# Sharing the low-half subtraction of the group norm between GpSimd and the Vector engine, with a second progress semaphore

A Trainium2 kernel in raw Bass, reviewed for correctness before it was run.

## The reference

~~~python
import numpy as np
import jax
import jax.numpy as jnp
def _softmax(x, axis=-1):
    return jax.nn.softmax(x, axis=axis)
def _gelu(x):
    return jax.nn.gelu(x, approximate=True)
def _silu(x):
    return jax.nn.silu(x)
def _sigmoid(x):
    return jax.nn.sigmoid(x)
def _layernorm(x, axis=-1, eps=1e-05):
    m = jnp.mean(x, axis=axis, keepdims=True)
    v = jnp.var(x, axis=axis, keepdims=True)
    return (x - m) / jnp.sqrt(v + eps)
def _scatter_add(tgt, idx, src, axis=0):
    return tgt.at[idx].add(src)
def _segment_sum(src, seg, n):
    return jax.ops.segment_sum(src, seg, n)
kernel_name = 'mk_conv_preact_d2_conv_nhwc768_r2_1bedc6'
def setup_inputs(seed: int=0):
    np.random.seed(seed)
    _w = jnp.asarray
    def _rec_inputs():
        import jax
        import jax.numpy as jnp
        _gk = jax.random.key(seed)
        x = -0.0005058 + 1 * jax.random.normal(jax.random.fold_in(_gk, 1), (2, 48, 48, 384), jnp.float32)
        return x
    x = _rec_inputs()
    def _L0_conv_setup():
        import jax, jax.numpy as jnp
        import numpy as np
        D_MODEL = 384
        D_HEAD = 32
        N_HEADS = D_MODEL // D_HEAD
        KERNEL = 7
        NEG_INF = -1e+30
        def make_neighbourhood_mask(kernel_h, kernel_w, canvas_h, canvas_w):
            h_ramp = jnp.arange(canvas_h)
            w_ramp = jnp.arange(canvas_w)
            h_pos, w_pos = jnp.meshgrid(h_ramp, w_ramp, indexing='ij')
            start_h = jnp.clip(h_pos - kernel_h // 2, 0, canvas_h - kernel_h)[..., None, None]
            end_h = start_h + kernel_h
            start_w = jnp.clip(w_pos - kernel_w // 2, 0, canvas_w - kernel_w)[..., None, None]
            end_w = start_w + kernel_w
            h_range = h_ramp.reshape(1, 1, canvas_h, 1)
            w_range = w_ramp.reshape(1, 1, 1, canvas_w)
            mask = (h_range >= start_h) & (h_range < end_h) & (w_range >= start_w) & (w_range < end_w)
            return mask.reshape(canvas_h * canvas_w, canvas_h * canvas_w)
        key = jax.random.key(seed)
        k1, k2, k3, k4, k5, k6 = jax.random.split(key, 6)
        x = jax.random.normal(k1, (2, 48, 48, D_MODEL), dtype=jnp.float32)
        registers = jax.random.normal(k2, (16, D_MODEL), dtype=jnp.float32)
        scale = 1.0 / np.sqrt(D_MODEL)
        qkv_w = jax.random.normal(k3, (3 * D_MODEL, D_MODEL), dtype=jnp.float32) * scale
        qkv_b = jax.random.normal(k4, (3 * D_MODEL,), dtype=jnp.float32) * 0.01
        out_w = jax.random.normal(k5, (D_MODEL, D_MODEL), dtype=jnp.float32) * scale
        out_b = jax.random.normal(k6, (D_MODEL,), dtype=jnp.float32) * 0.01
        return {'x': x, 'registers': registers, 'qkv_w': qkv_w, 'qkv_b': qkv_b, 'out_w': out_w, 'out_b': out_b}
    _L0_conv_all = _L0_conv_setup()
    _L0_conv_in = {k: v for k, v in _L0_conv_all.items() if k in ('registers', 'qkv_w', 'qkv_b', 'out_w', 'out_b')}
    del _L0_conv_all
    def _L1_conv_setup():
        import jax, jax.numpy as jnp
        import numpy as np
        B, H, W, C = (32, 32, 32, 384)
        E = 4
        TOPK = 2
        HD = int(C * 0.25)
        key = jax.random.key(seed)
        ks = jax.random.split(key, 7)
        x = jax.random.normal(ks[0], (B, H, W, C), dtype=jnp.float32)
        router_w = jax.random.normal(ks[1], (E, C), dtype=jnp.float32) * 0.02
        router_b = jnp.zeros((E,), dtype=jnp.float32)
        fc1_w = jax.random.normal(ks[2], (E, HD, C), dtype=jnp.float32) * (1.0 / np.sqrt(C))
        fc1_b = jax.random.normal(ks[3], (E, HD), dtype=jnp.float32) * 0.01
        fc2_w = jax.random.normal(ks[4], (E, C, HD), dtype=jnp.float32) * (1.0 / np.sqrt(HD))
        fc2_b = jax.random.normal(ks[5], (E, C), dtype=jnp.float32) * 0.01
        return {'x': x, 'router_w': router_w, 'router_b': router_b, 'fc1_w': fc1_w, 'fc1_b': fc1_b, 'fc2_w': fc2_w, 'fc2_b': fc2_b}
    _L1_conv_all = _L1_conv_setup()
    _L1_conv_in = {k: v for k, v in _L1_conv_all.items() if k in ('router_w', 'router_b', 'fc1_w', 'fc1_b', 'fc2_w', 'fc2_b')}
    del _L1_conv_all
    return {'x': x, 'L0_conv_registers': _L0_conv_in['registers'], 'L0_conv_qkv_w': _L0_conv_in['qkv_w'], 'L0_conv_qkv_b': _L0_conv_in['qkv_b'], 'L0_conv_out_w': _L0_conv_in['out_w'], 'L0_conv_out_b': _L0_conv_in['out_b'], 'L1_conv_router_w': _L1_conv_in['router_w'], 'L1_conv_router_b': _L1_conv_in['router_b'], 'L1_conv_fc1_w': _L1_conv_in['fc1_w'], 'L1_conv_fc1_b': _L1_conv_in['fc1_b'], 'L1_conv_fc2_w': _L1_conv_in['fc2_w'], 'L1_conv_fc2_b': _L1_conv_in['fc2_b']}
def reference(x, L0_conv_registers, L0_conv_qkv_w, L0_conv_qkv_b, L0_conv_out_w, L0_conv_out_b, L1_conv_router_w, L1_conv_router_b, L1_conv_fc1_w, L1_conv_fc1_b, L1_conv_fc2_w, L1_conv_fc2_b):
    import jax
    import jax.numpy as jnp
    def _L0_conv_ref(x, registers, qkv_w, qkv_b, out_w, out_b):
        import jax, jax.numpy as jnp
        import numpy as np
        D_MODEL = 384
        D_HEAD = 32
        N_HEADS = D_MODEL // D_HEAD
        KERNEL = 7
        NEG_INF = -1e+30
        def make_neighbourhood_mask(kernel_h, kernel_w, canvas_h, canvas_w):
            h_ramp = jnp.arange(canvas_h)
            w_ramp = jnp.arange(canvas_w)
            h_pos, w_pos = jnp.meshgrid(h_ramp, w_ramp, indexing='ij')
            start_h = jnp.clip(h_pos - kernel_h // 2, 0, canvas_h - kernel_h)[..., None, None]
            end_h = start_h + kernel_h
            start_w = jnp.clip(w_pos - kernel_w // 2, 0, canvas_w - kernel_w)[..., None, None]
            end_w = start_w + kernel_w
            h_range = h_ramp.reshape(1, 1, canvas_h, 1)
            w_range = w_ramp.reshape(1, 1, 1, canvas_w)
            mask = (h_range >= start_h) & (h_range < end_h) & (w_range >= start_w) & (w_range < end_w)
            return mask.reshape(canvas_h * canvas_w, canvas_h * canvas_w)
        n, h, w, _ = x.shape
        nh, e = (N_HEADS, D_HEAD)
        s = h * w
        r = registers.shape[0]
        qkv = x @ qkv_w.T + qkv_b
        qkv = qkv.reshape(n, h, w, 3, nh, e)
        qkv = qkv.transpose(3, 0, 4, 1, 2, 5).reshape(3, n, nh, s, e)
        q, k, v = (qkv[0], qkv[1], qkv[2])
        reg_kv = registers @ qkv_w[D_MODEL:].T + qkv_b[D_MODEL:]
        reg_kv = reg_kv.reshape(r, 2, nh, e).transpose(1, 2, 0, 3)
        reg_k = jnp.broadcast_to(reg_kv[0][None], (n, nh, r, e))
        reg_v = jnp.broadcast_to(reg_kv[1][None], (n, nh, r, e))
        k_cat = jnp.concatenate([k, reg_k], axis=-2)
        v_cat = jnp.concatenate([v, reg_v], axis=-2)
        mask = make_neighbourhood_mask(KERNEL, KERNEL, h, w)
        mask_cat = jnp.concatenate([mask, jnp.ones((s, r), dtype=bool)], axis=-1)
        scale = 1.0 / jnp.sqrt(jnp.asarray(e, dtype=x.dtype))
        scores = jnp.einsum('bnqe,bnke->bnqk', q, k_cat) * scale
        scores = jnp.where(mask_cat[None, None], scores, NEG_INF)
        attn = jax.nn.softmax(scores, axis=-1)
        o = jnp.einsum('bnqk,bnke->bnqe', attn, v_cat)
        o = o.transpose(0, 2, 1, 3).reshape(n, h, w, nh * e)
        return o @ out_w.T + out_b
    def _L1_conv_ref(x, router_w, router_b, fc1_w, fc1_b, fc2_w, fc2_b):
        import jax, jax.numpy as jnp
        import numpy as np
        B, H, W, C = (32, 32, 32, 384)
        E = 4
        TOPK = 2
        HD = int(C * 0.25)
        b, h, w, c = x.shape
        xt = x.reshape(b, h * w, c)
        logits = jnp.einsum('bsc,ec->bse', xt, router_w) + router_b
        probs = jax.nn.softmax(logits, axis=-1)
        topk_w, topk_idx = jax.lax.top_k(probs, TOPK)
        topk_w = topk_w / (jnp.sum(topk_w, axis=-1, keepdims=True) + 1e-08)
        combine = jnp.sum(jax.nn.one_hot(topk_idx, E, dtype=xt.dtype) * topk_w[..., None], axis=-2)
        hmid = jax.nn.gelu(jnp.einsum('bsc,ehc->bseh', xt, fc1_w) + fc1_b, approximate=False)
        hw = hmid * combine[..., None]
        out = jnp.einsum('bseh,ech->bsc', hw, fc2_w)
        out = out + jnp.einsum('bse,ec->bsc', combine, fc2_b)
        return out.reshape(b, h, w, c)
    def _gn(v, G=32, eps=1e-05):
        B_, H_, W_, C_ = v.shape
        g = v.reshape(B_, H_, W_, G, C_ // G)
        m = jnp.mean(g, axis=(1, 2, 4), keepdims=True)
        s = jnp.var(g, axis=(1, 2, 4), keepdims=True)
        return ((g - m) / jnp.sqrt(s + eps)).reshape(v.shape)
    def _ln_c(v, eps=1e-06):
        m = jnp.mean(v, axis=-1, keepdims=True)
        s = jnp.var(v, axis=-1, keepdims=True)
        return (v - m) / jnp.sqrt(s + eps)
    def _ln_t(v, eps=1e-05):
        m = jnp.mean(v, axis=-1, keepdims=True)
        s = jnp.var(v, axis=-1, keepdims=True)
        return (v - m) / jnp.sqrt(s + eps)
    def _to_tokens(v):
        B_, H_, W_, C_ = v.shape
        return v.reshape(B_, H_ * W_, C_)
    def _from_tokens(t, like):
        return t.reshape(like.shape)
    x = x + _L0_conv_ref(_gn(x), L0_conv_registers, L0_conv_qkv_w, L0_conv_qkv_b, L0_conv_out_w, L0_conv_out_b)
    x = x + _L1_conv_ref(_gn(x), L1_conv_router_w, L1_conv_router_b, L1_conv_fc1_w, L1_conv_fc1_b, L1_conv_fc2_w, L1_conv_fc2_b)
    return x
_drawn_inputs = setup_inputs
def setup_inputs(seed=0):
    import zlib
    import numpy as np
    out = dict(_drawn_inputs(seed))
    spreads = {'L1_conv_router_b': (0.0, 0.1)}
    factors = {'L0_conv_qkv_b': 2.865, 'L1_conv_fc1_b': 8.0, 'L1_conv_fc2_b': 8.0}
    for name, (base, spread) in spreads.items():
        noise = np.random.default_rng([zlib.crc32(name.encode()), seed]).standard_normal(out[name].shape)
        drawn = base * np.exp(spread * noise) if base else spread * noise
        out[name] = jnp.asarray(drawn.astype(out[name].dtype))
    for name, factor in factors.items():
        out[name] = (out[name] * factor).astype(out[name].dtype)
    return out
~~~

## The kernel before

This version passed the check below.

Parts that the change does not touch are left out, as marked.

~~~python
import concourse.bass as bass
import concourse.mybir as mybir
from contextlib import ExitStack
F32, F16, BF16, U16 = mybir.dt.float32, mybir.dt.float16, mybir.dt.bfloat16, mybir.dt.uint16
ALU, ACT = mybir.AluOpType, mybir.ActivationFunctionType
AX = mybir.AxisListType.X
IMAGES, H, W, C = 2, 48, 48, 384
N = H * W
P = 128
KC = C // P
HEADS, DH = 4, 32
REGS = 16
WIN = 7
TR, TC = 8, 16
STRIPS, TPS = H // TR, W // TC
TILES = STRIPS * TPS
SN = TPS * P
RR, RC = TR + WIN - 1, TC + WIN - 1
RK = RR * RC
KEYS = RK + REGS
ROWS = (5, 5, 4)
LEN = (5 * RC, 5 * RC, 4 * RC + REGS)
AT = (0, 5 * RC, 10 * RC)
GROUPS, EPS = 32, 1e-5
WS = 16.0
SCORE = DH ** -0.5 / WS ** 2
EXPERTS, HID = 4, 96
LAST0 = H - TR - 3
PADROWS = LAST0 + RR - H
KPAD = PADROWS * W
STAGES = IMAGES * KC
GCH = 2 * SN
GN_STEPS = KC * (N // GCH)
def build(nc, x, wqkv, wo, fc1, fc2, rw, regs, qkb, bv, ob, fb1, fb2, rb, masks, gmat, ident, ident16, tri, pick, out):
    ctx = ExitStack()
    with ctx:
        sb = lambda name, shape, dt=F32: ctx.enter_context(nc.sbuf_tensor(name, shape, dt))
        sem = lambda name: ctx.enter_context(nc.semaphore(name))
        X = sb("X", [P, IMAGES * KC * N])
        XH = sb("XH", [P, IMAGES * 2 * KC * N], F16)
        QS = sb("QS", [P, HEADS * N], F16)
        KS = sb("KS", [P, HEADS * N + KPAD], F16)
        KRS = sb("KRS", [P, HEADS, KC, REGS], F16)
        WQ = sb("WQ", [P, 2, KC, 3 * C], F16)
        WO = sb("WO", [P, 2, KC, C], F16)
        OS = sb("OS", [P, 2 * N], F16)
        PT = sb("PT", [P, 2, HEADS, C])
        PR = sb("PR", [P, 2, KEYS])
        VR = sb("VR", [P, 2, 3, P])
        MK = sb("MK", [P, 2, TPS, KEYS], U16)
        O32 = sb("O32", [P, 2, P])
        RX = sb("RX", [P, 2, P])
        RB = sb("RB", [P, 2, P])
        ID = sb("ID", [P, P])
        QT = sb("QT", [P, 2, 2, SN], F16)
        KT = sb("KT", [P, 2, 2, SN], F16)
        VT = sb("VT", [P, 2, TPS, P])
        BV = sb("BV", [P, C])
        KR = sb("KR", [P, 2, KC, REGS], F16)
        RG = sb("RG", [P, 2, KC, REGS], F16)
        SM = sb("SM", [P, 116])
        ps = ctx.enter_context(nc.psum_tensor("ps", [P, 8, 512], F32))
# ... lines 63 to 77 left out
        ptf = PT[:, :, :, :].rearrange("p a h n -> p (a h n)")
        gtmp = OS[:, :].bitcast(F32).rearrange("p (t n) -> p t n", t=3)
        G = ptf[:, 2 * GCH:2 * GCH + KC * C].rearrange("p (k n) -> p k n", k=KC)
        st6 = O32[:, :, :].rearrange("p t n -> p (t n)")[:, 0:KC * STRIPS * 6].rearrange("p (c s e) -> p c s e", c=KC, e=6)
# ... lines 82 to 92 left out
        PICK = rest[:, C:2 * C]
        ID16 = rest[:, 2 * C:2 * C + P]
        HW = ptf.bitcast(F16)[:, 0:12 * SN].rearrange("p (a s k n) -> p a s k n", a=2, s=2, k=KC)
        k32 = KS[:, 0:4 * 2304].bitcast(F32)
        GE = k32[:, 0:2 * SN].rearrange("p (t n) -> p t n", t=2)
        HF = k32[:, 2 * SN:4 * SN].rearrange("p (t n) -> p t n", t=2)
        r32 = k32[:, 4 * SN:4 * SN + 1024]
        LG = r32[:, 0:72].rearrange("p (t e) -> p t e", e=EXPERTS)
        EX = r32[:, 72:144].rearrange("p (t e) -> p t e", e=EXPERTS)
        SE = r32[:, 144:216].rearrange("p (t e) -> p t e", e=EXPERTS)
        CB = r32[:, 216:288].rearrange("p (t e) -> p t e", e=EXPERTS)
        RK_ = r32[:, 288:360].rearrange("p (t e) -> p t e", e=EXPERTS)
        M1 = r32[:, 360:378]
        ZS = r32[:, 378:396]
        S2 = r32[:, 396:414]
        TRI = r32[:, 416:432].rearrange("p (i j) -> p i j", j=EXPERTS)
        GT = r32[:, 432:720].rearrange("p (t i j) -> p t i j", i=EXPERTS, j=EXPERTS)
        EQ = r32[:, 720:1008].rearrange("p (t i j) -> p t i j", i=EXPERTS, j=EXPERTS)
        ks16 = KS[:, 2 * (4 * SN + 1024):]
        CT = ks16[:, 0:N]
        CS = ks16[:, N:N + TILES * 96].rearrange("p (t n) -> p t n", t=TILES)
        vscr = nc.dram_tensor("vscr", [N + PADROWS * W, P], F32, kind="Internal").ap()
        vrscr = nc.dram_tensor("vrscr", [REGS, C], F32, kind="Internal").ap()
        qkscr = nc.dram_tensor("qkscr", [2, 2, P, N], F16, kind="Internal").ap()
        krscr = nc.dram_tensor("krscr", [2, P, KC * REGS], F16, kind="Internal").ap()
        v_rows = vscr.rearrange("(r c) d -> r c d", c=W)
        v_tiles = vscr[0:N, :].rearrange("(a r b c) d -> a b r c d", r=TR, b=TPS, c=TC)
        xs = lambda img, c, n0, n: X[:, bass.ds(img * (KC * N) + c * N + n0, n)]
        xh = lambda img, s, c, n0, n: XH[:, bass.ds(img * (2 * KC * N) + (s * KC + c) * N + n0, n)]
        S_BANK = lambda h: ps[:, h, :]
        T_BANK = lambda i: ps[:, 4 + i, :]
        O_BANK = lambda i: ps[:, 6 + i, :]
        names = """w_in wo_in r_in c_in b_in id_in whi wlo wohi wolo rhi rlo b16 kr_mm kr_hi kr_lo vr_mm vr_sb vr_out
            ob_add chain gn_st gn_mm gn_var gn_sd gn_par gn_hi gn_t gn_lo
            q_mm k_mm v_mm q_hi k_hi q_lo k_lo v_sb q_in k_in kr_out krs_in vreg_in m_inner m_first m_next m_last pv norm ohi osplit rinv rx rbs op_mm op_done
            f_in fhi flo b2_in b2z b2s moe_in lg_mm ex_in ex_out comb csz cs_hi ct_mm cb_mm ct_sb kpad vpad c2_in
            h_mm ge hf hh hl y_mm y_done y_out""".split()
        s = {n: sem(n) for n in names}
        x_in = [[sem(f"x_in{i}{c}") for c in range(KC)] for i in range(IMAGES)]
        q_out, k_out, v_out, v_in = ([sem(f"{n}{i}") for i in (0, 1)] for n in ("q_out", "k_out", "v_out", "v_in"))
        s_mm, ttr, exd, trd, evd = ([sem(f"{n}{h}") for h in range(HEADS)] for n in ("s_mm", "ttr", "exd", "trd", "evd"))
        CREDIT = 2
        credited = [s[n] for n in ("q_lo", "k_lo", "v_sb", "pv", "norm", "osplit", "op_done", "ge", "hf", "hl",
                                   "y_done", "q_in", "k_in")] + [ttr[3]] + q_out + k_out + v_in + s_mm + exd + trd + evd
        gone = lambda n: n + 1
        done = lambda n: n + 1 + CREDIT
        start = lambda n: n + CREDIT
        V_START = 16
        Y_CREDIT = 2 * KC
        def counted(eng, sem, count, least=1):
            count = eng.to_reg(count)
            eng.wait_ge(sem, least)
            eng.wait_ge(sem, count)
        block = ctx.enter_context(nc.Block())
        def strip_walk(eng, st, body):
            t0, p0 = eng.snap(st * TILES), eng.snap(st * (TILES // 2))
            body(0, 0, t0, p0)
# ... lines 150 to 158 left out
        def expert_walk(eng, img, hidden, result, before_last=None):
            def both(i, m, prior):
                n0 = eng.snap(img * STRIPS + m * 2)
                hidden(i, n0 + i, m * 2 + i)
                if prior and result:
                    result(i - 1, n0 + (i - 1), m * 2 + (i - 1))
            both(0, 0, False)
            with eng.Fori(0, 2) as m:
# ... lines 167 to 181 left out
        def _(sp):
# ... lines 183 to 199 left out
            with sp.Fori(0, IMAGES) as img:
                with sp.Fori(0, KC) as g:
# ... lines 202 to 207 left out
                    for h in range(HEADS):
                        counted(sp, s_mm[h], st * TILES + CREDIT)
                    def pair(m):
                        use = sp.snap(st * (STRIPS // 2) + m)
                        sp.wait_ge(s["q_in"], use * 48 + CREDIT)
                        sp.wait_ge(s["k_in"], use * 48 + CREDIT)
                        for i in (0, 1):
                            n = sp.snap(st * STRIPS + m * 2 + i)
                            for q, (stage, name, full, moved) in enumerate(((QT, "q", q_out, s["q_lo"]), (KT, "k", k_out, s["k_lo"]))):
                                counted(sp, s[name + "_hi"], n + 1)
                                counted(sp, moved, done(n))
                                sp.dma_start(qkscr[q].rearrange("s p n -> p s n")[:, :, bass.ds(m * (2 * SN) + i * SN, SN)],
                                             stage[:, i, :, :]).then_inc(full[i], 16)
                        for q, (stack, full, name, parts) in enumerate(((QS, q_out, "q_in", (0, 0, 1)), (KS, k_out, "k_in", (0, 1, 0)))):
                            for i in (0, 1):
                                counted(sp, full[i], use * 16 + 16 + CREDIT, 16 + CREDIT)
                            for j, part in enumerate(parts):
                                sp.dma_start(stack[DH * j:DH * (j + 1), 0:HEADS * N].rearrange("d (h n) -> d h n", h=HEADS)[
# ... lines 226 to 250 left out
                    for i in (0, 1):
                        counted(sp, v_out[i], st * (3 * 48) + (2 * 48 + V_START), 2 * 48 + V_START)
                    for t in (0, 1):
                        region(t, 0, sp.snap(st * TILES))
                    pair(STRIPS // 2 - 1)
                    for i in (0, 1):
                        counted(sp, v_out[i], st * (3 * 48) + (3 * 48 + V_START), 3 * 48 + V_START)
                    strip_walk(sp, st, regions)
            sp.wait_ge(s_mm[3], STAGES * TILES + CREDIT)
# ... lines 260 to 264 left out
                sp.dma_start(dst, src).then_inc(s["moe_in"], 16)
            sp.dma_start(G2, gmat).then_inc(s["c2_in"], 16)
            with sp.Fori(0, IMAGES) as img:
                with sp.Fori(0, STRIPS) as a:
                    n = sp.snap(img * STRIPS + a)
                    sp.wait_ge(s["y_done"], n * KC + KC + CREDIT)
                    sp.dma_start(out[bass.ds(img, 1), :, :, bass.ds(a * SN, SN)].rearrange("i p k n -> (i p) k n"),
                                 x_strip(img, a)).then_inc(s["y_out"], 16)
            sp.wait_ge(s["y_out"], 16 * IMAGES * STRIPS)
        @block.gpsimd
        def _(pool):
            nc.gpsimd.memset(KS[:, HEADS * N:], 0.0).then_inc(s["kpad"], 1)
            for src, dst, name in ((gmat, G, "c_in"), (regs, rraw, "r_in"), (ident, ID[:, :], "id_in"), (bv.partition_broadcast(P), BV[:, :], "b_in"),
                                   (qkb, cols["qkb"], "b_in"), (ob, cols["ob"], "b_in"), (fb1, cols["fb1"], "b_in"),
                                   (rb.partition_broadcast(P), cols["rb"], "b_in")):
                pool.dma_start(dst, src).then_inc(s[name], 16)
            pool.wait_ge(s["kpad"], 1)
            half = KPAD // 2
            for i in (0, 1):
                pool.dma_start(vscr[N + half * i:N + half * (i + 1), :].rearrange("r d -> (r d)").rearrange("(p n) -> p n", p=P),
                               KS[:, HEADS * N:].bitcast(F32)).then_inc(v_out[i], 16)
            def low_halves(img, n):
                for i in range(GN_STEPS):
                    c, n0 = i % KC, i // KC * GCH
                    counted(pool, s["gn_t"], n * GN_STEPS + i + 1)
                    pool.wait_ge(s["gn_hi"], n * GN_STEPS + i + 1)
                    nc.gpsimd.tensor_tensor(xh(img, 1, c, n0, GCH), gtmp[:, i % 3, :], xh(img, 0, c, n0, GCH),
                                            ALU.subtract).then_inc(s["gn_lo"], 1)
            low_halves(0, 0)
            def attention(img, g):
                st = pool.snap(img * KC + g)
                for i in (0, 1):
                    counted(pool, v_in[i], st * (TILES // 2 * 48) + CREDIT)
                with pool.Fori(0, STRIPS // 2) as m:
                    for i in (0, 1):
                        n = pool.snap(st * STRIPS + m * 2 + i)
                        counted(pool, s["v_sb"], done(n))
                        for b in range(TPS):
                            pool.dma_start(v_tiles[bass.ds(m * 2 + i, 1), b].rearrange("a r c d -> (a r) c d"),
                                           VT[:, i, b, :]).then_inc(v_out[i], 16)
                with pool.If_eq(pool.to_reg(g), 1):
                    low_halves(pool.snap(1 - img), pool.snap(img + 1))
                    pool.wait_ge(s["gn_lo"], img * GN_STEPS + 2 * GN_STEPS)
                def split(t, n0, tile0):
                    counted(pool, s["norm"], done(tile0 + t))
                    hi, lo = OS[:, bass.ds(n0, P)], OS[:, bass.ds(n0 + N, P)]
                    nc.gpsimd.tensor_copy(hi, O32[:, t % 2, :]).then_inc(s["ohi"], 1)
                    pool.wait_ge(s["ohi"], tile0 + t + 1)
                    nc.gpsimd.tensor_tensor(lo, O32[:, t % 2, :], hi, ALU.subtract).then_inc(s["osplit"], 1)
                def step(i, m, tile0, pair0):
                    for b in range(TPS):
                        t = 3 * i + b
                        counted(pool, s["pv"], gone(tile0 + t))
                        counted(pool, s["rinv"], tile0 + t + 1)
                        nc.gpsimd.tensor_copy(RX[:, t % 2, :].rearrange("p (h d) -> p h d", h=HEADS),
                                              ri[:, t % 2, :].unsqueeze(2).broadcast_to([P, HEADS, DH])).then_inc(s["rx"], 1)
                        if t >= 2:
                            split(t - 2, pool.snap(m * (2 * SN) + (t - 2) * P), tile0)
                strip_walk(pool, st, step)
                for t in (TILES - 2, TILES - 1):
                    split(t, pool.snap(st * 0 + t * P), pool.snap(st * TILES))
            with pool.Fori(0, IMAGES) as img:
                with pool.Fori(0, KC) as g:
                    attention(img, g)
            pool.wait_ge(s_mm[3], STAGES * TILES + CREDIT)
            nc.gpsimd.memset(B2, 0.0).then_inc(s["b2z"], 1)
            nc.gpsimd.memset(CS, 0.0).then_inc(s["csz"], 1)
            low_halves(1, IMAGES + 1)
            with pool.Fori(0, IMAGES * STRIPS // 2) as m:
                for i in (0, 1):
                    for k in range(KC):
                        unit = pool.snap(m * (2 * KC) + (i * KC + k))
                        pool.wait_ge(s["hf"], done(unit))
                        pool.wait_ge(s["hh"], unit + 1)
                        nc.gpsimd.tensor_tensor(HW[:, i, 1, k, :], HF[:, (i * KC + k) % 2, :], HW[:, i, 0, k, :],
                                                ALU.subtract).then_inc(s["hl"], 1)
        @block.vector
        def _(dve):
            V = nc.vector
            for i, x_ in enumerate(credited):
                V.memset(cols["credit"][:, i:i + 1], 0.0).then_inc(x_, CREDIT)
            V.memset(cols["credit"][:, 42:43], 0.0).then_inc(s["y_mm"], Y_CREDIT)
            def chain(base):
                k = [0]
                def link(ins):
                    k[0] += 1
                    ins.then_inc(s["chain"], 1)
                    counted(dve, s["chain"], base + k[0])
                return link, k
            def statistics(img, n, link, first=False):
# ... lines 355 to 357 left out
                    for j in range(STRIPS):
                        last = V.bn_stats(st6[:, c, j, :], xs(img, c, j * SN, SN))
                link(last)
                for c in range(KC):
                    last = V.bn_aggr(mv[:, c, :], st6[:, c, :, :].rearrange("p s e -> p (s e)"))
                link(last)
                link(V.tensor_tensor(cols["sq"], mv[:, :, 0], mv[:, :, 0], ALU.mult))
                V.tensor_tensor(mv[:, :, 1], mv[:, :, 1], cols["sq"], ALU.add).then_inc(s["gn_st"], 1)
            def parameters(n, link):
                dve.wait_ge(s["gn_mm"], n + 1)
                link(V.tensor_copy(cols["gs"], ps[:, 7, 0:2 * KC]))
                link(V.tensor_tensor(cols["sq"], gs[:, :, 0], gs[:, :, 0], ALU.mult))
                V.scalar_tensor_tensor(out=cols["var"], in0=gs[:, :, 1], scalar=EPS, in1=cols["sq"],
                                       op0=ALU.add, op1=ALU.subtract).then_inc(s["gn_var"], 1)
                dve.wait_ge(s["gn_sd"], n + 1)
                link(V.reciprocal(cols["rstd"], cols["sd"]))
                V.scalar_tensor_tensor(out=cols["nb"], in0=gs[:, :, 0], scalar=-1.0, in1=cols["rstd"],
                                       op0=ALU.mult, op1=ALU.mult).then_inc(s["gn_par"], 1)
                dve.wait_ge(s["gn_par"], n + 1)
            def normalised(img, n, steps):
                for i in steps:
                    c, n0 = i % KC, i // KC * GCH
                    if not (isinstance(n, int) and n * GN_STEPS + i < 3):
                        counted(dve, s["gn_lo"], n * GN_STEPS + i - 2)
                    V.tensor_scalar(gtmp[:, i % 3, :], xs(img, c, n0, GCH), cols["rstd"][:, c:c + 1],
                                    cols["nb"][:, c:c + 1], ALU.mult, ALU.add).then_inc(s["gn_t"], 1)
            GN_LINKS = 6
            link, k = chain(0)
            statistics(0, 0, link, first=True)
            dve.wait_ge(s["r_in"], 16)
            dve.wait_ge(s["rhi"], 1)
            V.tensor_tensor(flat(RG, 1), rraw, flat(RG, 0), ALU.subtract).then_inc(s["rlo"], 1)
            dve.wait_ge(s["w_in"], 16)
            for j in range(KC):
                dve.wait_ge(s["whi"], j + 1)
                V.scalar_tensor_tensor(out=WQ[:, 1, j, :], in0=wraw[:, j * 3 * C:(j + 1) * 3 * C], scalar=WS, in1=WQ[:, 0, j, :],
                                       op0=ALU.mult, op1=ALU.subtract).then_inc(s["wlo"], 1)
            parameters(0, link)
            assert k[0] == GN_LINKS
            normalised(0, 0, range(GN_STEPS))
            dve.wait_ge(s["b_in"], 16 * 5)
            V.tensor_scalar(cols["qkb16"], cols["qkb"], WS, None, ALU.mult).then_inc(s["b16"], 1)
            dve.wait_ge(s["kr_hi"], 1)
            dve.wait_ge(s["b16"], 1)
            for g in range(KC):
                last = V.scalar_tensor_tensor(out=KR[:, 1, g, :], in0=ps[:, 6, REGS * g:REGS * (g + 1)],
                                              scalar=cols["qkb16"][:, KC + g:KC + g + 1], in1=KR[:, 0, g, :],
                                              op0=ALU.add, op1=ALU.subtract)
            last.then_inc(s["kr_lo"], 1)
            dve.wait_ge(s["vr_mm"], 1)
# ... lines 408 to 411 left out
            V.scalar_tensor_tensor(out=flat(WO, 1), in0=oraw, scalar=WS, in1=flat(WO, 0), op0=ALU.mult,
                                   op1=ALU.subtract).then_inc(s["wolo"], 1)
            def maxima(t, tile0, mask, heads):
                p = t % 2
                for h in heads:
                    counted(dve, s_mm[h], done(tile0 + t))
                    V.tensor_tensor_reduce(out=S_BANK(h)[:, 0:KEYS], in0=S_BANK(h)[:, 0:KEYS], in1=mask.bitcast(BF16),
                                           scale=-SCORE, scalar=3e38, op0=ALU.add, op1=ALU.min,
# ... lines 420 to 428 left out
            with dve.Fori(0, IMAGES) as img:
                with dve.Fori(0, KC) as g:
                    st = dve.snap(img * KC + g)
                    other = dve.snap(1 - img)
                    link, k = chain(dve.snap(img * GN_LINKS + GN_LINKS))
                    with dve.If_eq(dve.to_reg(g), 1):
                        for c in range(KC):
                            dve.wait_ge(x_in[1][c], 16)
                        counted(dve, s["osplit"], st * TILES + CREDIT)
                        statistics(other, img + 1, link)
                    def projected(m, i, last=False):
# ... lines 440 to 443 left out
                        V.scalar_tensor_tensor(out=QT[:, i, 1, :], in0=ps[:, 3 * i, 0:SN],
                                               scalar=cols["qkb16"][:, bass.ds(g, 1)], in1=QT[:, i, 0, :],
                                               op0=ALU.add, op1=ALU.subtract).then_inc(s["q_lo"], 1)
                        dve.wait_ge(s["k_hi"], n + 1)
                        dve.wait_ge(k_out[i], use * 16 + CREDIT)
                        V.scalar_tensor_tensor(out=KT[:, i, 1, :], in0=ps[:, 3 * i + 1, 0:SN],
                                               scalar=cols["qkb16"][:, bass.ds(g + KC, 1)], in1=KT[:, i, 0, :],
                                               op0=ALU.add, op1=ALU.subtract).then_inc(s["k_lo"], 1)
                        if last:
                            dve.wait_ge(s["m_inner"], 16)
# ... lines 454 to 465 left out
                    with dve.If_eq(dve.to_reg(g), 0):
                        counted(dve, s["gn_t"], img * GN_STEPS + GN_STEPS)
                        counted(dve, s["gn_hi"], img * GN_STEPS + GN_STEPS)
                        for c in range(KC):
                            V.tensor_scalar(xs(img, c, 0, N), xs(img, c, 0, N), cols["ob"][:, c:c + 1], None, ALU.add
                                            ).then_inc(s["ob_add"], 1)
                    projected(STRIPS // 2 - 1, 0)
                    projected(STRIPS // 2 - 1, 1, last=True)
                    with dve.If_eq(dve.to_reg(g), 1):
                        parameters(dve.snap(img + 1), link)
                        normalised(other, dve.snap(img + 1), range(GN_STEPS))
                    def step(i, m, tile0, pair0):
                        for b in range(TPS):
# ... lines 479 to 499 left out
                    normalise(TILES - 2, dve.snap(st * TILES))
                    dve.wait_ge(s["ob_add"], img * KC + KC)
                    for a in range(STRIPS):
                        dve.wait_ge(s["op_mm"], st * STRIPS + (a + 1))
# ... lines 504 to 511 left out
            dve.wait_ge(s["osplit"], STAGES * TILES + CREDIT)
            link, k = chain((IMAGES + 1) * GN_LINKS)
            dve.wait_ge(s["fhi"], 3)
            for raw, w in ((rwraw, RWs), (f1raw, W1), (f2raw, W2)):
                if w is W1:
                    statistics(1, IMAGES + 1, link)
                V.scalar_tensor_tensor(out=flat(w, 1), in0=raw, scalar=WS, in1=flat(w, 0), op0=ALU.mult,
                                       op1=ALU.subtract).then_inc(s["flo"], 1)
            dve.wait_ge(s["b2s"], 1)
            V.scalar_tensor_tensor(out=B2[64:68, :], in0=b2raw[64:68, :], scalar=WS, in1=B2[64:68, :], op0=ALU.mult,
                                   op1=ALU.subtract).then_inc(s["flo"], 1)
            parameters(IMAGES + 1, link)
            normalised(1, IMAGES + 1, range(3))
            dve.wait_ge(s["moe_in"], 48)
            dve.wait_ge(s["csz"], 1)
            LINKS = 13
            def router(img):
                link, k = chain((IMAGES + 2) * GN_LINKS + img * LINKS)
                dve.wait_ge(s["lg_mm"], (img + 1) * (TILES // 6))
                bc = lambda ap: ap.unsqueeze(2).broadcast_to([P, TILES, EXPERTS])
# ... lines 532 to 534 left out
                link(V.reduce_max(M1, LG, AX))
                V.tensor_tensor(EX, LG, bc(M1), ALU.subtract).then_inc(s["ex_in"], 1)
                pair = [P, TILES, EXPERTS, EXPERTS]
                lj, li = LG.unsqueeze(2).broadcast_to(pair), LG.unsqueeze(3).broadcast_to(pair)
# ... lines 539 to 552 left out
                V.tensor_copy(CS[:, :, 64:64 + EXPERTS], CS[:, :, 0:EXPERTS])
                V.tensor_tensor(CS[:, :, 32:32 + EXPERTS], CB, CS[:, :, 0:EXPERTS], ALU.subtract).then_inc(s["comb"], 1)
                assert k[0] == LINKS
            router(0)
            normalised(1, IMAGES + 1, range(3, GN_STEPS))
            with dve.Fori(0, IMAGES) as img:
                def weigh(i, n, a):
# ... lines 560 to 573 left out
        def _(act):
            A = nc.scalar.activation
            def deviation(n):
                act.wait_ge(s["gn_var"], n + 1)
                A(cols["sd"], cols["var"], ACT.Sqrt).then_inc(s["gn_sd"], 1)
            def normalised(img, n, steps=range(GN_STEPS)):
                act.wait_ge(s["gn_par"], n + 1)
                for i in steps:
                    c, n0 = i % KC, i // KC * GCH
                    A(xh(img, 0, c, n0, GCH), xs(img, c, n0, GCH), ACT.Identity, bias=cols["nb"][:, c:c + 1],
                      scale=cols["rstd"][:, c:c + 1]).then_inc(s["gn_hi"], 1)
            act.wait_ge(s["r_in"], 16)
            A(flat(RG, 0), rraw, ACT.Copy).then_inc(s["rhi"], 1)
# ... lines 587 to 612 left out
            with act.Fori(0, IMAGES) as img:
                with act.Fori(0, KC) as g:
                    st = act.snap(img * KC + g)
                    def projected(m, i):
                        n = act.snap(st * STRIPS + m * 2 + i)
                        use = act.snap(st * (STRIPS // 2) + m)
                        counted(act, s["q_mm"], n + 1)
                        act.wait_ge(q_out[i], use * 16 + CREDIT)
                        A(QT[:, i, 0, :], ps[:, 3 * i, 0:SN], ACT.Identity, bias=cols["qkb16"][:, bass.ds(g, 1)]
                          ).then_inc(s["q_hi"], 1)
                        counted(act, s["k_mm"], n + 1)
                        act.wait_ge(k_out[i], use * 16 + CREDIT)
                        A(KT[:, i, 0, :], ps[:, 3 * i + 1, 0:SN], ACT.Identity,
# ... lines 626 to 662 left out
            router(0)
            normalised(1, IMAGES + 1, range(4, GN_STEPS))
            with act.Fori(0, IMAGES) as img:
                act.wait_ge(s["y_mm"], img * (STRIPS * KC) + Y_CREDIT)
# ... lines 667 to 684 left out
        def _(pe):
# ... lines 686 to 692 left out
            def group_means(n, G):
                pe.wait_ge(s["gn_st"], n + 1)
                for j in range(KC):
                    for k in range(KC):
                        last = mm(ps[:, 7, 2 * j:2 * j + 2], G[:, k, j * P:(j + 1) * P], mv[:, k, :], start=(k == 0), stop=(k == KC - 1))
                last.then_inc(s["gn_mm"], 1)
            pe.wait_ge(s["c_in"], 16)
            group_means(0, G)
# ... lines 701 to 705 left out
            last.then_inc(s["kr_mm"], 1)
            pe.wait_ge(s["gn_var"], 1)
            split_product(ps[0:REGS, 7, 0:C], lambda a, k: RG[:, a, k, :], lambda b, k: WQ[:, b, k, 2 * C:3 * C]
                          ).then_inc(s["vr_mm"], 1)
# ... lines 710 to 728 left out
            def values(t, tile0, pair0, c):
                p = t % 2
                if c == 0:
                    values_ready(t, tile0, pair0)
                for h in range(HEADS):
                    mm(O_BANK(p)[DH * h:DH * (h + 1), 0:P], VR[0:LEN[c], p, c, DH * h:DH * (h + 1)],
                       PT[0:LEN[c], p, h, c * P:(c + 1) * P], start=(c == 0), stop=(c == 2))
                if c == 2:
                    pe.wait_ge(s["rx"], tile0 + t + 1)
                    nc.tensor.transpose(O_BANK(p)[:, P:2 * P], RX[:, p, :], ID[:, :]).then_inc(s["pv"], 1)
            def values_ready(t, tile0, pair0):
                p = t % 2
                for h in range(HEADS):
                    pe.wait_ge(evd[h], done(tile0 + t))
                pe.wait_ge(v_in[p], start((pair0 + t // 2 + 1) * 48))
                pe.wait_ge(s["norm"], gone(tile0 + t))
            with pe.Fori(0, IMAGES) as img:
                with pe.Fori(0, KC) as g:
                    st = pe.snap(img * KC + g)
                    def project(m, i, last=False):
                        n = pe.snap(st * STRIPS + m * 2 + i)
                        pe.wait_ge(s["op_done"], st * STRIPS + (1 + i))
                        if i == 0:
                            pe.wait_ge(s["gn_lo"], img * GN_STEPS + m * KC + KC)
                        x_ = lambda b, k: xh(img, b, k, m * (2 * SN) + i * SN, SN)
                        pe.wait_ge(s["q_lo"], gone(n))
                        split_product(ps[:, 3 * i, 0:SN], lambda a, k: WQ[:, a, k, bass.ds(g * P, P)], x_).then_inc(s["q_mm"], 1)
                        pe.wait_ge(s["k_lo"], gone(n))
                        split_product(ps[:, 3 * i + 1, 0:SN], lambda a, k: WQ[:, a, k, bass.ds(g * P + C, P)],
                                      lambda b, k: raster(x_(b, k))).then_inc(s["k_mm"], 1)
                        if last:
                            before = pe.snap(st * STRIPS + (STRIPS - 1 + CREDIT))
                            for name in ("q_lo", "k_lo", "v_sb"):
                                pe.wait_ge(s[name], before)
                            for name in ("q_in", "k_in"):
                                pe.wait_ge(s[name], st * (3 * 48) + (48 + CREDIT))
                            pe.wait_ge(s["krs_in"], 48)
                            for h in range(3):
                                scores(0, 0, pe.snap(st * TILES), g, h, 0, 0)
                        pe.wait_ge(s["v_sb"], gone(n))
                        for b_ in range(TPS):
                            done_ = split_product(ps[:, 3 * i + 2, P * b_:P * (b_ + 1)],
                                                  lambda a, k: xh(img, a, k, m * (2 * SN) + (i * SN + b_ * P), P),
                                                  lambda b, k: WQ[:, b, k, bass.ds(g * P + 2 * C, P)])
                        done_.then_inc(s["v_mm"], 1)
                        if last:
                            pe.wait_ge(s["q_lo"], done(n))
# ... lines 776 to 784 left out
                    with pe.If_eq(pe.to_reg(g), 1):
                        counted(pe, s["c2_in"], img * 16 + 16, 16)
                        group_means(pe.snap(img + 1), G)
                    for name in ("q_in", "k_in"):
# ... lines 789 to 806 left out
                            for h in range(HEADS):
                                transposes(t, tile0, h)
                                if nxt:
                                    scores(t + 1, m, tile0, g, h, *nxt)
                                if h and t:
                                    values(t - 1, tile0, pair0, h - 1)
                    strip_walk(pe, st, step)
                    def output(a):
                        pe.wait_ge(s["osplit"], st * TILES + ((a + 1) * TPS + CREDIT))
                        pe.wait_ge(s["op_done"], gone(st * STRIPS + a))
                        for j in range(KC):
                            last = split_product(ps[:, 3 * (a % 2) + j, 0:SN],
                                                 lambda a, k: WO[:, a, :, :].rearrange("p k n -> p (k n)")[:, bass.ds(g * C + j * P, P)],
                                                 lambda b, k: OS[:, b * N + a * SN:b * N + (a + 1) * SN], steps=1)
                        last.then_inc(s["op_mm"], 1)
                    output(0)
                    for c in range(3):
                        values(TILES - 1, pe.snap(st * TILES), pe.snap(st * (TILES // 2)), c)
                    for a in range(1, STRIPS):
                        output(a)
            pe.wait_ge(s["flo"], 1)
            pe.wait_ge(s["op_done"], STAGES * STRIPS + CREDIT)
            def logits(img, first=0, last_=TILES // 6):
                pe.wait_ge(s["gn_lo"], (img + IMAGES + 1) * GN_STEPS)
                with pe.Fori(first, last_) as q:
                    for t in range(6):
                        last = split_product(ps[:, 5, bass.ds(q * (6 * EXPERTS) + t * EXPERTS, EXPERTS)],
                                             lambda a, k: xh(img, a, k, q * (6 * P) + t * P, P), lambda b, k: RWs[:, b, k, :])
                    last.then_inc(s["lg_mm"], 1)
            logits(0, 0, 2)
            pe.wait_ge(s["c2_in"], (IMAGES + 1) * 16)
            group_means(IMAGES + 1, G2)
            logits(0, 2, 3)
            pe.wait_ge(s["flo"], 4)
            pe.wait_ge(s["moe_in"], 48)
            pe.wait_ge(s["gn_var"], IMAGES + 2)
            with pe.Fori(0, IMAGES) as img:
                pe.wait_ge(s["comb"], img + 1)
                pe.wait_ge(s["hf"], img * (STRIPS * KC) + CREDIT)
                for t in range(TILES):
                    last = nc.tensor.transpose(ct_bank(t // 6)[:, t % 6 * P:(t % 6 + 1) * P], CS[:, t, :], ID16)
                last.then_inc(s["ct_mm"], 1)
                pe.wait_ge(s["ct_sb"], img + 1)
                def hidden(i, n, a):
                    a_ = a
                    for k_ in range(KC):
                        u = (3 * i + k_) % 2
                        pe.wait_ge(s["ge"], gone(n * KC + k_))
                        split_product(ps[:, u, 0:SN], lambda a, k: W1[:, a, k, k_ * P:(k_ + 1) * P],
                                      lambda b, k: xh(img, b, k, a_ * SN, SN)).then_inc(s["h_mm"], 1)
                        if k_ == 0:
                            pe.wait_ge(s["hf"], n * KC + CREDIT)
# ... lines 859 to 887 left out
def kernel(x, L0_conv_registers, L0_conv_qkv_w, L0_conv_qkv_b, L0_conv_out_w, L0_conv_out_b, L1_conv_router_w,
# ... lines 889 to 923 left out
    aps = {n: nc.dram_tensor(f"in_{n}", a.shape, mybir.dt.from_np(a.dtype), kind="ExternalInput").ap() for n, a in arrays.items()}
    out = nc.dram_tensor("out", (IMAGES, P, KC, N), F32, kind="ExternalOutput").ap()
# ... lines 926 to 931 left out
~~~

## The change

The group norm stores its result as an fp16 high half and an fp16 residual, and GpSimd formed all nine residual blocks. The change gives the middle block of every three to the Vector engine, which already writes the fp32 staging block, so that GpSimd is less of a bottleneck. Vector progress is counted in a new semaphore `gn_lo_v`, three per norm, while `gn_lo` now counts six per norm. Every visible consumer waits on the semaphore or semaphores that cover what it needs.

~~~diff
--- before.py
+++ after.py
@@ -30,8 +30,9 @@
 KPAD = PADROWS * W
 STAGES = IMAGES * KC
 GCH = 2 * SN
 GN_STEPS = KC * (N // GCH)
+LO_V, LO_P = GN_STEPS // 3, 2 * GN_STEPS // 3
 def build(nc, x, wqkv, wo, fc1, fc2, rw, regs, qkb, bv, ob, fb1, fb2, rb, masks, gmat, ident, ident16, tri, pick, out):
     ctx = ExitStack()
     with ctx:
         sb = lambda name, shape, dt=F32: ctx.enter_context(nc.sbuf_tensor(name, shape, dt))
@@ -122,9 +123,9 @@
         S_BANK = lambda h: ps[:, h, :]
         T_BANK = lambda i: ps[:, 4 + i, :]
         O_BANK = lambda i: ps[:, 6 + i, :]
         names = """w_in wo_in r_in c_in b_in id_in whi wlo wohi wolo rhi rlo b16 kr_mm kr_hi kr_lo vr_mm vr_sb vr_out
-            ob_add chain gn_st gn_mm gn_var gn_sd gn_par gn_hi gn_t gn_lo
+            ob_add chain gn_st gn_mm gn_var gn_sd gn_par gn_hi gn_t gn_lo gn_lo_v
             q_mm k_mm v_mm q_hi k_hi q_lo k_lo v_sb q_in k_in kr_out krs_in vreg_in m_inner m_first m_next m_last pv norm ohi osplit rinv rx rbs op_mm op_done
             f_in fhi flo b2_in b2z b2s moe_in lg_mm ex_in ex_out comb csz cs_hi ct_mm cb_mm ct_sb kpad vpad c2_in
             h_mm ge hf hh hl y_mm y_done y_out""".split()
         s = {n: sem(n) for n in names}
@@ -284,8 +285,10 @@
                 pool.dma_start(vscr[N + half * i:N + half * (i + 1), :].rearrange("r d -> (r d)").rearrange("(p n) -> p n", p=P),
                                KS[:, HEADS * N:].bitcast(F32)).then_inc(v_out[i], 16)
             def low_halves(img, n):
                 for i in range(GN_STEPS):
+                    if i % 3 == 1:
+                        continue
                     c, n0 = i % KC, i // KC * GCH
                     counted(pool, s["gn_t"], n * GN_STEPS + i + 1)
                     pool.wait_ge(s["gn_hi"], n * GN_STEPS + i + 1)
                     nc.gpsimd.tensor_tensor(xh(img, 1, c, n0, GCH), gtmp[:, i % 3, :], xh(img, 0, c, n0, GCH),
@@ -303,9 +306,10 @@
                             pool.dma_start(v_tiles[bass.ds(m * 2 + i, 1), b].rearrange("a r c d -> (a r) c d"),
                                            VT[:, i, b, :]).then_inc(v_out[i], 16)
                 with pool.If_eq(pool.to_reg(g), 1):
                     low_halves(pool.snap(1 - img), pool.snap(img + 1))
-                    pool.wait_ge(s["gn_lo"], img * GN_STEPS + 2 * GN_STEPS)
+                    counted(pool, s["gn_lo_v"], img * LO_V + 2 * LO_V)
+                    pool.wait_ge(s["gn_lo"], img * LO_P + 2 * LO_P)
                 def split(t, n0, tile0):
                     counted(pool, s["norm"], done(tile0 + t))
                     hi, lo = OS[:, bass.ds(n0, P)], OS[:, bass.ds(n0 + N, P)]
                     nc.gpsimd.tensor_copy(hi, O32[:, t % 2, :]).then_inc(s["ohi"], 1)
@@ -377,11 +381,18 @@
             def normalised(img, n, steps):
                 for i in steps:
                     c, n0 = i % KC, i // KC * GCH
                     if not (isinstance(n, int) and n * GN_STEPS + i < 3):
-                        counted(dve, s["gn_lo"], n * GN_STEPS + i - 2)
+                        counted(dve, *((s["gn_lo"], n * LO_P + i // 3 * 2 - 1), (s["gn_lo_v"], n * LO_V + i // 3),
+                                       (s["gn_lo"], n * LO_P + i // 3 * 2))[i % 3])
                     V.tensor_scalar(gtmp[:, i % 3, :], xs(img, c, n0, GCH), cols["rstd"][:, c:c + 1],
                                     cols["nb"][:, c:c + 1], ALU.mult, ALU.add).then_inc(s["gn_t"], 1)
+                    if i % 3 == 2:
+                        j, c = i - 1, (i - 1) % KC
+                        counted(dve, s["gn_hi"], n * GN_STEPS + (j + 1))
+                        counted(dve, s["gn_t"], n * GN_STEPS + (j + 1))
+                        V.tensor_tensor(xh(img, 1, c, n0, GCH), gtmp[:, 1, :], xh(img, 0, c, n0, GCH),
+                                        ALU.subtract).then_inc(s["gn_lo_v"], 1)
             GN_LINKS = 6
             link, k = chain(0)
             statistics(0, 0, link, first=True)
             dve.wait_ge(s["r_in"], 16)
@@ -748,9 +759,10 @@
                     def project(m, i, last=False):
                         n = pe.snap(st * STRIPS + m * 2 + i)
                         pe.wait_ge(s["op_done"], st * STRIPS + (1 + i))
                         if i == 0:
-                            pe.wait_ge(s["gn_lo"], img * GN_STEPS + m * KC + KC)
+                            pe.wait_ge(s["gn_lo"], img * LO_P + m * 2 + 2)
+                            pe.wait_ge(s["gn_lo_v"], img * LO_V + m + 1)
                         x_ = lambda b, k: xh(img, b, k, m * (2 * SN) + i * SN, SN)
                         pe.wait_ge(s["q_lo"], gone(n))
                         split_product(ps[:, 3 * i, 0:SN], lambda a, k: WQ[:, a, k, bass.ds(g * P, P)], x_).then_inc(s["q_mm"], 1)
                         pe.wait_ge(s["k_lo"], gone(n))
@@ -826,9 +838,10 @@
                         output(a)
             pe.wait_ge(s["flo"], 1)
             pe.wait_ge(s["op_done"], STAGES * STRIPS + CREDIT)
             def logits(img, first=0, last_=TILES // 6):
-                pe.wait_ge(s["gn_lo"], (img + IMAGES + 1) * GN_STEPS)
+                pe.wait_ge(s["gn_lo"], (img + IMAGES + 1) * LO_P)
+                pe.wait_ge(s["gn_lo_v"], (img + IMAGES + 1) * LO_V)
                 with pe.Fori(first, last_) as q:
                     for t in range(6):
                         last = split_product(ps[:, 5, bass.ds(q * (6 * EXPERTS) + t * EXPERTS, EXPERTS)],
                                              lambda a, k: xh(img, a, k, q * (6 * P) + t * P, P), lambda b, k: RWs[:, b, k, :])
~~~

## The check

The check is the build for the chip, then a run in the instruction-level simulator with its race detector on. The run must end, and the outputs must be finite and agree with the reference within bounds. The ways it can end:

A. it passes
B. a data race: two accesses to the same memory (SBUF, PSUM or DRAM) that nothing orders, a PSUM bank conflict among them
C. a semaphore race: a wait that different increments can meet, or an increment or clear that is not ordered with a wait and can change what the wait sees
D. deadlock or hang: instructions wait on each other for ever, whether the build finds the cycle, the simulator stops, or the run times out
E. NaN or inf turns up in an output or on the way
F. wrong values: finite, but they differ from the reference by more than the check allows
G. a read of memory that was never written or still holds another tile's data, or an access out of bounds
H. the build refuses the kernel: no space, an operand or instruction that the hardware rules do not allow, or a check of the builder such as low-precision accumulation
I. the chip stops the program with an error

## The review, before the run

Numbers used: N = 2304, GCH = 768, GN_STEPS = 9, LO_V = 3, LO_P = 6. Norms are n = 0 (image 0), 1 (image 1), 2 (image 0 again), 3 (image 1 again).

**Reuse of the three `gtmp` slots.** GpSimd now handles steps 0, 2, 3, 5, 6, 8, which reach counts 1 to 6.
- Slot 0, step 3k, needs step 3k-3, count 2k-1. The wait is `n * LO_P + i // 3 * 2 - 1`. For k = 0 it is 6n-1, which is step 6 of the previous norm.
- Slot 2, step 3k+2, needs step 3k-1, count 2k, as written.
- Slot 1, step 3k+1, needs the Vector subtraction of step 3k-2, count k of `gn_lo_v`, as written.
- For n = 0 the first three steps skip the wait. Steps 3, 4, 5 then wait for 1, 1, 2. For n = 3 the first waits are 17, 9, 18, all reachable from three earlier norms.

**The new subtraction.** It runs after step i with i % 3 == 2, so j = i-1 and c = 1. `n0` still belongs to the same triple because j // 3 == i // 3. It waits for `gn_hi` and for its own `gn_t` at 9n+j+1, so both the ACT write and the same-engine write are fenced. The split `range(3)` and `range(3, GN_STEPS)` never cuts a triple. An fp32 minus fp16 to fp16 `V.tensor_tensor` already appears for `RG`. Both inputs start at partition 0.

**OS, which aliases `gtmp`.**
- In g == 1, GpSimd must not write OS in `split` while the Vector engine still reads slot 1. It waits for `gn_lo_v` at 3(img+2) and `gn_lo` at 6(img+2), the exact totals after n = img+1.
- For n = 0, PE's `project` waits reach 6 and 3 before the last pair. Scores, `norm` and `split` follow from that.
- Earlier PE reads of OS are covered by the existing `op_mm` and `osplit` waits on the Vector engine.

**XH readers.** Pair m needs steps 3m to 3m+2. PE waits for 6·img+2m+2 and 3·img+m+1, which is exact for m = 0, 1, 2. `logits` waits for 18 and 9, then 24 and 12, which are the totals after n = 2 and n = 3. The high half of block 1 is covered too, since `gn_hi` counts ACT steps in order. Overwriting the low half of an image follows PE's last reads through the Vector engine's `op_mm` waits at each stage end.

**Deadlock.** This is the place that deserves the least trust. The Vector engine now waits directly for `gn_hi` up to step 7, where it previously reached only step 5 through `gn_lo`.
- In the prologue and in g == 1, ACT's `normalised` needs only `gn_par`, which is already given. The default `steps` covers all nine, although those call sites are not shown.
- For n = 3, the Vector engine's `range(3)` precedes `router(0)` and needs two ACT steps. The remaining ACT range starts at 4, so ACT does four steps before its own router.
- After the router both engines finish their ranges. GpSimd's `low_halves` needs only `gn_t` and `gn_hi`, so no cycle forms.

**Semaphores.** `gn_lo` is raised only by GpSimd and `gn_lo_v` only by the Vector engine, so no wait has two possible suppliers. About 117 are named, well below the 256 per core in the Trainium skill's overview. An unseen `gn_lo` wait with the old scale of nine would hang, but every visible use was rescaled.

**Build.** The Vector loop body gains six register waits and six dynamic XH addresses. GpSimd built a comparable body of nine steps before, so register pressure is a small risk.

**Numerics.** The operation and rounding targets are unchanged, and no PSUM bank is touched.

Chances: A 88%, B 3%, C 2%, D 3%, E 0.5%, F 1%, G 0.5%, H 2%, I 0%.

Forecast: A

## The result

The version passed the check.

## Which parts matter

Each of these was run through the same check:

- the change without its part at lines 307 to 307 (from `pool.wait_ge(s["gn_lo"], img * GN_STEPS + 2 * GN_STEPS)`) of the kernel before: deadlocked ("DeadlockException: Deadlock detected! / simulate(): machine quiescent with 11 timeline(s) still parked — deadlock: /   core 0 I-1887: parked on SemWait { wait: SyncWait { sync_type: semaphore, id: 197, ant_name: Some("s_mm0"), wait_mode: sem_ge_reg, wait_value: None, wait_reg: Some("DVE_tmp_1883") }, receive_overhead_ns: 7 }")
- the change without its part at lines 381 to 384 (from `counted(dve, s["gn_lo"], n * GN_STEPS + i - 2)`) of the kernel before: deadlocked ("DeadlockException: Deadlock detected! / simulate(): machine quiescent with 11 timeline(s) still parked — deadlock: /   core 0 I-1255: parked on SemWait { wait: SyncWait { sync_type: semaphore, id: 128, ant_name: Some("gn_lo"), wait_mode: sem_ge_reg, wait_value: None, wait_reg: Some("DVE_val_6_1251") }, receive_overhead_ns: 7 }")
- the change without its part at lines 752 to 830 (from `pe.wait_ge(s["gn_lo"], img * GN_STEPS + m * KC + KC)`) of the kernel before: deadlocked ("DeadlockException: Deadlock detected! / simulate(): machine quiescent with 5 timeline(s) still parked — deadlock: /   core 0 I-259: parked on SemWait { wait: SyncWait { sync_type: semaphore, id: 133, ant_name: Some("q_hi"), wait_mode: sem_ge_reg, wait_value: None, wait_reg: Some("SP_tmp_254") }, receive_overhead_ns: 0 }")

## Why

The change holds because each consumer now waits on the counts that its block's actual producer raises, at the new scale. N = 2304 and GCH = 768 give GN_STEPS = 9, so GpSimd raises `gn_lo` six times per norm and the Vector engine raises `gn_lo_v` three times.

**Staging slots on the Vector engine.** Slot 0 at step 3k needs GpSimd's step 3k-3, slot 1 needs the Vector subtraction of step 3k-2, and slot 2 needs GpSimd's step 3k-1. The three entries `n * LO_P + i // 3 * 2 - 1`, `n * LO_V + i // 3` and `n * LO_P + i // 3 * 2` give exactly those counts.

The run with the old wait and without the Vector subtraction shows the cost of the old scale. For n = 0 the old wait at i = 8 asks for `gn_lo` 6. GpSimd's sixth increment is its step 8, which first needs `gn_t` 9.
- On the Vector engine, that wait stands before the `tensor_scalar` which raises `gn_t` to 9.
- On GpSimd, the wait for `gn_t` 9 stands before the subtraction which raises `gn_lo` to 6.

Each waits for the other. The tool's parked wait on `gn_lo`, with register `DVE_val_6_1251`, fits this.

**GpSimd before it reuses OS.** The new lines ask for 6(img+2) of `gn_lo` and 3(img+2) of `gn_lo_v`. For img = 0 the old line asked for 18, but only 12 increments exist at that point. Further increments come from `low_halves` in the g == 1 trip of img = 1, later in GpSimd's own code. GpSimd therefore waits for itself. The tool prints a wait on `s_mm0`, which fits a downstream effect: PE's `values` waits for `rx`, and GpSimd raises `rx` for this stage only after the stuck line.

**PE in `project`.** The new waits ask for 2m+2 and m+1 at img = 0, that is 6 and 3 for the last pair. The old wait asked for 9 there, while `gn_lo` stands at 6 until the norm inside g == 1. PE's wait is in the g = 0 trip. GpSimd's `low_halves` for the next norm is in its g = 1 trip, behind GpSimd work that needs PE's results. The printed wait on `q_hi` fits a projection that never finishes. That run also restored the old `logits` wait, so it says nothing separate about that wait.

**The new subtraction.** `counted(dve, s["gn_hi"], n * GN_STEPS + (j + 1))` orders the Scalar engine's high half before the read. `counted(dve, s["gn_t"], n * GN_STEPS + (j + 1))` orders the Vector engine's own staging write before it. The subtraction sits after step 3k+2, so at most step 7 of `gn_hi` is needed. For the last norm the first triple needs only two Scalar steps before `router(0)`.

A small slip in the slot 1 wait would hang: asking for `i // 3 + 1` would make the Vector engine wait for a subtraction that stands later in its own stream (not run). Asking one less in the slot 2 wait would let step 3k+2 overwrite a slot that GpSimd may still read (not run).

**Not settled.** All three runs test counts that are too high. None drops one new wait on `gn_hi`, `gn_t` or `gn_lo_v` by itself (not run), so none shows which of them the race detector needs. The `gn_lo_v` wait on GpSimd may be redundant for OS, because `split` also waits for `norm`, which the Vector engine raises later in its own order. The chains from the stuck line to the printed waits are worked out from the code, since only one parked wait is printed per run.

## On a chip

The pass leaves open whether the split saves time. By the Trainium skill's SBUF page, a Vector instruction with two SBUF inputs contends with a GpSimd instruction that reads SBUF, and both subtractions are of that kind. No chip run or timing is shown.

## The review in hindsight

The forecast was right, and the deciding step was the count of each semaphore's totals per norm against every visible wait: 6 and 3 for the last projection pair, 6(img+2) and 3(img+2) before GpSimd reuses OS, and the three slot waits in turn.

The review also said that a `gn_lo` wait left at the old scale of nine "would hang". The three runs with old waits restored deadlocked in just that way, at three different places.

It called the `gn_hi` dependence the least trusted place and closed it by placing the Vector and Scalar ranges of the last norm in code order. The pass bears that out, though no run isolates it. No real flaw shows in its arithmetic.

## What to carry to other kernels

When part of a semaphore's increments moves to another engine, list every wait on it and recompute the total available at that point. In the runs above, a wait left on the old scale deadlocked in each of three places, once with an engine waiting for its own later code. The parked wait that the tool prints can be downstream: two of the three lines named a semaphore that the change does not touch. In these runs the restored old counts were too high and the kernel hung, so they say nothing about a wait that is missing.
